# A change to a kernel

A Trainium2 kernel in raw Bass. Each change is traced through the code before it is run; then its result is given, and at the end why.

## The inputs

From the reference program:

~~~python
kernel_name = 'mk_conv_preact_d4_conv_nhwc256_r4_08f536'
~~~

The reference program's inputs, by name, type and shape:

~~~text
x: float32 [8, 16, 16, 64]
L0_conv_weight: float32 [144, 16, 16]
L0_conv_bias: float32 [16, 16]
L0_conv_gamma: float32 [16]
L0_conv_beta: float32 [16]
L0_conv_alpha: float32 [1]
L1_conv_Wq: float32 [64, 64]
L1_conv_Wk: float32 [64, 64]
L1_conv_Wv: float32 [64, 64]
L1_conv_w_lr: float32 [64]
L1_conv_w_forget: float32 [64]
L1_conv_w_eta: float32 [64]
L1_conv_w1_0: float32 [64, 128]
L1_conv_w2_0: float32 [128, 64]
L1_conv_w1_1: float32 [64, 128]
L1_conv_w2_1: float32 [128, 64]
L2_conv_W_qkv: float32 [192, 64]
L3_conv_in_w: float32 [64, 192]
L3_conv_in_b: float32 [192]
L3_conv_out_w: float32 [64, 64]
L3_conv_out_b: float32 [64]
L3_conv_gamma: float32 [64]
L3_conv_beta: float32 [64]
~~~

## The kernel

This version passes the check below. Parts that the changes do not touch are left out, as marked.

~~~python
from contextlib import ExitStack
import numpy as np
import concourse.bass as bass
from concourse import mybir
F32 = mybir.dt.float32
BF16 = mybir.dt.bfloat16
ALU = mybir.AluOpType
ACT = mybir.ActivationFunctionType
AX_X = mybir.AxisListType.X
B, H, W, C = 8, 16, 16, 64
BH, J = 2, 4
HW = H * W
POS = J * HW
NT = 2 * POS
P = 128
E1 = 128
NS = H
TOK = B * W
NK = 9
PADW = H + 6
NHD = 8
BANK = 512
GEPS = 1e-5
GC = 0.044715
GS = float(np.sqrt(2.0 / np.pi))
EXP_PARTS = ((0, 4), (4, NK))
# ... lines 27 to 33 stand in the diff
def _const_layout():
    at = 0
    for name, width in (("ident", P), ("pair_half", P), ("sum16", P), ("ones64", P), ("dup64", P),
# ... lines 37 to 40 left out
    return at
NCONST = _const_layout()
PARAM_COLS = {}
# ... lines 44 to 50 stand in the diff
        at += width
    return at
NPARAM = _param_layout()
def conv_attn_scan_kernel(nc, xs_d, band_d, const_d, param_d, out_d):
    ctx = ExitStack()
    with ctx:
        def sb(name, shape):
            return ctx.enter_context(nc.sbuf_tensor(name, shape, F32))
        sems = {}
        def sem(name):
            if name not in sems:
                sems[name] = ctx.enter_context(nc.semaphore(name))
            return sems[name]
        ps = ctx.enter_context(nc.psum_tensor("ps", [P, 8, BANK], F32))
# ... lines 65 to 67 left out
        def cst(name, rows=P):
            a, b = CONST_COLS[name]
            return const[0:rows, a:b]
        def par(name):
            a, b = PARAM_COLS[name]
            return param[:, a:b]
        ident = cst("ident")
# ... lines 75 to 103 left out
        xc = sb("xc", [P, POS])
# ... lines 105 to 114 left out
        k_now = sb("k_now", [P, P])
        v_neg = sb("v_neg", [P, NS * TOK])
        silu_ex = sb("silu_ex", [P, NT])
        gates = sb("gates", [6, POS])
        gsum = sb("gsum", [6, J * NS])
        vals = sb("vals", [6, J * NS])
        eta_e = sb("eta_e", [P, NS * 8])
        keep_e = sb("keep_e", [P, NS * 8])
        eta_d = sb("eta_d", [P, NS * J])
        keep_d = sb("keep_d", [P, NS * J])
        lrn = sb("lrn", [P, NS])
        we = mem_cols(3, 8 * C)
        w10 = mem_cols(J * E1)
        wd = mem_cols(3, J * E1)
        qe = mem_cols(3, 8 * C)
        q10 = mem_cols(J * E1)
        tok_lr = mem_cols(4, P)
        tok_raw = mem_cols(4, P)
        dz0_tok = mem_cols(P)
        dh_tok = mem_cols(P)
        mem_cols(BANK + 2 * P)
        zero = sb("zero", [P, BANK])
        zero_bf = zero[:, 0:BANK // 2].bitcast(BF16)
        act_u = sb("act_u", [P, 2, P])
# ... lines 139 to 144 stand in the diff
        z_t0 = sb("z_t0", [P, 2, P])
        h1bd = sb("h1bd", [P, P])
        k_inv = sb("k_inv", [P, 2 * J * BH])
        q_inv = sb("q_inv", [P, 2 * J * BH])
        rbd = sb("rbd", [P, P])
        dhbd = sb("dhbd", [P, P])
# ... lines 151 to 157 stand in the diff
        hf = sb("hf", [P, POS])
        xh = sb("xh", [P, POS])
        aq = kraw
# ... lines 161 to 164 left out
        att = att_cols(NK, P)
        rs = att_cols(P)
        attx = (qraw, qt)
# ... lines 168 to 178 stand in the diff
        ROW = W * (H + 1)
        mem_again, att_again, conv_again = carve(arena_mem), carve(arena_att), carve(arena_conv)
        lam = mem_again(B * ROW)
        inp = mem_again(B * ROW)
        sw = mem_again(B * ROW)
        rw = att_again(B * ROW)
        lam_b = att_again(HW * (B + 1))
        inp_b = att_again(HW * (B + 1))
        fb = conv_again(HW * (B + 1))
        rb = sb("rb", [P, HW * (B + 1)])
        tot = conv_again(NT)
        xrow = mem_again(2, J, P)
        sig_i = v_neg
        silu = silu_ex
        rest = kbd
# ... lines 194 to 200 left out
        xo = xh[:, :].rearrange("p (q j n) -> p q j n", q=2, j=J)
        NWC = 4
        def seq_w(buf, lo, hi):
            return buf[:, :].rearrange("p (b w s) -> p b s w", w=W, s=H + 1)[:, lo:hi, 1:H + 1, :]
        def seq_b(buf, n):
            return buf[:, :].rearrange("p (w h s) -> p s h w", w=W, h=H)[:, 1 + 2 * n:3 + 2 * n]
        def seqs_b(buf, wc):
            n = W // NWC * H * (B + 1)
            return buf[:, wc * n:(wc + 1) * n]
        def bhw(ap, n=B):
            return ap.rearrange("p (b h w) -> p b h w", b=n, h=H)
# ... lines 212 to 214 left out
        block = ctx.enter_context(nc.Block())
        @block.sync
        def _(sp):
# ... lines 218 to 221 left out
            for q, half_ready in enumerate(("xo_ready", "xo_last")):
                sp.wait_ge(sem(half_ready), 1)
                sp.dma_start(out_d[:, q, :, :], xo[:, q, :, :]).then_inc(sem("out_done"), 16)
            sp.wait_ge(sem("out_done"), 32)
        @block.gpsimd
        def _(pool):
            pool.memset(zero[:, :], 0.0).then_inc(sem("pool_set"), 1)
            pool.memset(inv512[:, :], 1.0 / 512.0).then_inc(sem("pool_set"), 1)
            pool.memset(xpad[:, :, :, :], 0.0).then_inc(sem("pool_set"), 1)
            pool.memset(k_all[:, :], 0.0).then_inc(sem("pool_set"), 1)
            pool.memset(v_neg[:, :], 0.0).then_inc(sem("pool_set"), 1)
            pool.memset(kpad[:, :, :, :], 0.0).then_inc(sem("pool_set"), 1)
            pool.memset(vpad[:, :, :, :], 0.0).then_inc(sem("pool_set"), 1)
# ... lines 235 to 310 stand in the diff
            act.activation(sq[:, :, :], xs[:, :, :], ACT.Square).then_inc(sem("sq0"), 1)
            act.wait_ge(sem("const_in"), 16)
            act.wait_ge(sem("gvar0"), 1)
            act.activation(gst[:, 3, :], gst[:, 2, :], ACT.Sqrt, bias=cst("eps")).then_inc(sem("gstd0"), 1)
            act.wait_ge(sem("cvar"), 1)
            act.activation(csm[:, 2, :], csm[:, 1, :], ACT.Sqrt, bias=cst("eps")).then_inc(sem("cstd"), 1)
            act.wait_ge(sem("caff"), 1)
            for m in range(2):
                act.activation(relu_p[:, m, :], ps[:, m, :], ACT.Relu, bias=csm[:, 5, m:m + 1],
                               scale=csm[:, 4, m:m + 1]).then_inc(sem("relu"), 1)
                act.activation(relu_n[:, m, :], ps[:, m, :], ACT.Relu, bias=csm[:, 7, m:m + 1],
                               scale=csm[:, 6, m:m + 1]).then_inc(sem("relu"), 1)
            act.wait_ge(sem("x1_tp"), 1)
            for n in (1, 0):
                if n == 0:
                    act.wait_ge(sem("bn_part"), 2)
                act.activation(xc[:, n * BANK:(n + 1) * BANK], ps[:, 2 + n, :], ACT.Copy).then_inc(sem("x1_ready"), 1)
            act.wait_ge(sem("nvar"), 1)
            act.activation(nsm[:, 2, :], nsm[:, 1, :], ACT.Sqrt, bias=cst("eps")).then_inc(sem("nstd"), 1)
# ... lines 330 to 337 left out
            act.activation(k_inv[:, :], ps[:, 0, 0:2 * J * BH], ACT.Sqrt).then_inc(sem("kq_norm"), 1)
            act.wait_ge(sem("kq_done"), 2)
            act.activation(sq[:, :, :], ps[:, 4:6, :], ACT.Square).then_inc(sem("kq_sq"), 1)
            act.wait_ge(sem("pool_set"), POOL_SET["bd"])
            act.wait_ge(sem("v_done"), 1)
            for b2 in range(BH):
                act.activation(v_neg[:, :].rearrange("p (t j g w) -> p g t j w", t=NS, j=J, g=BH)[64 * b2:64 * b2 + 64, b2],
                               psf[64 * b2:64 * b2 + 64, 6 * BANK:8 * BANK].rearrange("p (j t w) -> p t j w", j=J, t=NS),
                               ACT.Copy, scale=-1.0).then_inc(sem("v_ready"), 1)
            act.activation(qraw[:, :], psf[:, 4 * BANK:6 * BANK], ACT.Copy).then_inc(sem("qraw"), 1)
            act.wait_ge(sem("kq_sum"), 2)
            act.activation(q_inv[:, :], ps[:, 0, 2 * J * BH:4 * J * BH], ACT.Sqrt).then_inc(sem("kq_norm"), 1)
            act.preload_act_table_set("gelu_apprx_tanh_and_others")
            act.wait_ge(sem("kbd_ready"), 1)
            act.activation(k_now[:, :], k_all[:, 0:P], ACT.Copy).then_inc(sem("k_now"), 1)
            with act.Fori(0, NS) as t:
                def hidden(i, done, ready, squared):
                    act.wait_ge(sem(done), t + 1)
                    act.activation(act_u[:, i, :], ps[:, 4, P * i:P * i + P], ACT.Gelu_apprx_tanh).then_inc(sem(ready), 1)
                    act.activation(z_sq[:, i, :], ps[:, 4, P * i:P * i + P], ACT.Square).then_inc(sem(squared), 1)
                def tanh(i, out, y, th):
                    act.wait_ge(sem(y), t + 1)
# ... lines 360 to 386 stand in the diff
            for i in range(2):
                for n in range(4):
                    act.wait_ge(sem("zf_done"), 4 * i + n + 1)
# ... lines 390 to 396 stand in the diff
            act.wait_ge(sem("aqkv_done"), 3)
            act.activation(vpad[:, :, 3:3 + H, 3:3 + W], bhw(psf[:, 4 * BANK:6 * BANK], J), ACT.Copy).then_inc(sem("av_ready"), 1)
            dph_scale = float((C // NHD) ** -0.5)
            for half, (first, end) in enumerate(EXP_PARTS):
                act.wait_ge(sem("sub_ready"), half + 1)
                act.activation(ex[:, first * P:end * P], att[:, first:end, :].rearrange("p k n -> p (k n)"), ACT.Exp,
                               scale=dph_scale).then_inc(sem("exp_done"), 1)
            def spread_heads(n, slot):
                if n >= 2:
                    act.wait_ge(sem("att_tp"), n - 1)
                act.activation(attx[n % 2][:, :].rearrange("p (h d) -> p h d", d=C // NHD),
                               psf[:, 6 * BANK + slot * P:6 * BANK + (slot + 1) * P].unsqueeze(2).broadcast_to([P, P, C // NHD]),
                               ACT.Copy).then_inc(sem("attx_ready"), 1)
# ... lines 410 to 416 left out
            act.wait_ge(sem("pool_set"), POOL_SET["scan"])
# ... lines 418 to 420 left out
                   .then_inc(sem("lam_ready"), 1)
# ... lines 422 to 427 left out
                   .then_inc(sem("lam_ready"), 1)
                act.activation(seq_b(lam_b, n), bhw(ps[:, n, :], 2), ACT.Sigmoid, bias=par("scan_b")[:, 0:1])\
                   .then_inc(sem("lam_b"), 1)
            for n in range(4):
                act.wait_ge(sem("inp_ready"), n + 1)
                act.activation(seq_b(inp_b, n), seq_w(inp, 2 * n, 2 * n + 2), ACT.Copy).then_inc(sem("inp_b"), 1)
# ... lines 434 to 450 left out
        def _(dve):
            linked = [0]
            def link(ins):
                linked[0] += 1
                ins.then_inc(sem("dve_link"), 1)
                dve.wait_ge(sem("dve_link"), linked[0])
# ... lines 457 to 465 left out
            dve.wait_ge(sem("pool_set"), POOL_SET["xpad"])
# ... lines 467 to 502 left out
            def group_norm(n):
                for j in (2, 3, 0, 1) if n == 2 else range(J):
                    if n == 2 and j == 0:
                        dve.wait_ge(sem("x3_ready"), 1)
# ... lines 507 to 524 left out
                link(dve.tensor_copy(nsm[:, 0:2, :], ps[:, NORM_BANK[n], 0:2 * J].rearrange("p (s j) -> p s j", s=2)))
                link(dve.tensor_tensor(nsm[:, 3, :], nsm[:, 0, :], nsm[:, 0, :], ALU.mult))
                dve.tensor_tensor(nsm[:, 1, :], nsm[:, 1, :], nsm[:, 3, :], ALU.subtract).then_inc(sem("nvar"), 1)
                dve.wait_ge(sem("nstd"), n + 1)
                link(dve.reciprocal(nsm[:, 5, :], nsm[:, 2, :]))
                for j in range(J):
# ... lines 531 to 543 stand in the diff
               .then_inc(sem("vals"), 1)
            dve.wait_ge(sem("kq_norm"), 1)
            link(dve.tensor_scalar(k_inv[:, :], k_inv[:, :], 1e-12, None, ALU.max))
            link(dve.reciprocal(k_inv[:, :], k_inv[:, :]))
            dve.tensor_copy(nrm[:, :].rearrange("p (n c) -> p n c", c=C),
                            k_inv[:, :].unsqueeze(2).broadcast_to([P, 2 * J * BH, C])).then_inc(sem("k_spread"), 1)
            dve.wait_ge(sem("pool_set"), POOL_SET["bd"])
# ... lines 551 to 562 left out
            for i, buf in ((0, eta_d), (1, keep_d)):
                dve.tensor_copy(buf[:, :].rearrange("p (t j) -> p j t", t=NS),
                                ps[:, 1, 256 + 64 * i:320 + 64 * i].rearrange("p (j t) -> p j t", j=J))
            dve.tensor_copy(lrn[:, :], ps[:, 1, 384:384 + NS]).then_inc(sem("coef_ready"), 1)
            dve.wait_ge(sem("kq_norm"), 2)
            link(dve.tensor_scalar(q_inv[:, :], q_inv[:, :], 1e-12, None, ALU.max))
            link(dve.reciprocal(q_inv[:, :], q_inv[:, :]))
# ... lines 570 to 595 stand in the diff
                    dve.scalar_tensor_tensor(z_y[:, i, :], z_sq[:, i, :], 1.0 / GC, ps[:, 4, P * i:P * i + P], ALU.add, ALU.mult)\
                       .then_inc(sem(y), 1)
# ... lines 598 to 612 stand in the diff
                dve.scalar_tensor_tensor(dz0_tok[:, :], tok_raw[:, 2, :], -2.0, ps[:, 5, 3 * P:4 * P], ALU.add, ALU.mult)\
# ... lines 614 to 629 stand in the diff
            dve.tensor_scalar(wme[:, 2, :], wms[:, 2, :], 1.0 / B, None, ALU.mult).then_inc(sem("wm_sum"), 1)
            dve.wait_ge(sem("hf_done"), 1)
            dve.tensor_tensor(hf[:, :], psf[:, 4 * BANK:6 * BANK], qt[:, :], ALU.add).then_inc(sem("hf_ready"), 1)
            dve.wait_ge(sem("hf_ready"), 1)
            link(dve.tensor_tensor(xh[:, :], xc[:, :], hf[:, :], ALU.add))
            dve.wait_ge(sem("hf_done"), 2)
            link(dve.tensor_tensor(xc[:, :], psf[:, 6 * BANK:8 * BANK], xh[:, :], ALU.add))
            group_norm(1)
            dve.tensor_scalar(wout[0:C, :], par("out_w")[0:C, 0:C], par("ln_gamma")[0:C], None, ALU.mult).then_inc(sem("wout"), 1)
            dve.wait_ge(sem("pool_set"), POOL_SET["kv"] - 1)
            dve.wait_ge(sem("aqkv_done"), 1)
            dve.tensor_copy(kpad[:, :, 3:3 + H, 3:3 + W], bhw(psf[:, 2 * BANK:4 * BANK], J)).then_inc(sem("ak_ready"), 1)
            dve.wait_ge(sem("ak_ready"), 1)
            dve.wait_ge(sem("aqkv_done"), 2)
            def gate_chunk(wc):
                n = W // NWC
                dve.wait_ge(sem("og_ready"), 4)
                dve.wait_ge(sem("sum_done"), wc + 1)
# ... lines 648 to 666 left out
                    dve.wait_ge(sem("odd_sum"), n // 2 - 1)
# ... lines 668 to 670 left out
                dve.tensor_tensor(bhw(out, J), bhw(att_cols_of(n), J), shifted(vpad, n), ALU.mult).then_inc(sem("pv_ready"), 1)
            def add_even(n):
                dve.wait_ge(sem("pv_ready"), n + 1)
# ... lines 674 to 686 left out
            dve.wait_ge(sem("odd_sum"), NK // 2)
# ... lines 688 to 690 left out
                dve.tensor_tensor(acc[:, half], acc[:, half], att_cols_of(NK)[:, half], ALU.mult).then_inc(sem("pv_ready"), 1)
            dve.wait_ge(sem("pv_ready"), NK + 2)
# ... lines 693 to 695 left out
            dve.tensor_scalar(forget_neg[:, :], par("scan_b")[:, 0:1], -1.0, None, ALU.mult)
# ... lines 697 to 706 left out
                dve.scalar_tensor_tensor(silu[:, cols], ps[:, 4 + n, :], par("scan_b")[:, 1:2], sig_i[:, cols], ALU.add, ALU.mult)\
                   .then_inc(sem("silu"), 1)
            def scan_along_h(n):
                rows = slice(2 * n * ROW, 2 * (n + 1) * ROW)
                dve.wait_ge(sem("lam_ready"), 2 * n + 1)
                dve.wait_ge(sem("inp_ready"), n + 1)
                dve.tensor_tensor_scan(sw[:, rows], lam[:, rows], inp[:, rows], 0.0, ALU.mult, ALU.add)
                dve.tensor_tensor_scan(rw[:, rows][:, ::-1], lam[:, rows][:, ::-1], inp[:, rows][:, ::-1], 0.0, ALU.mult, ALU.add)\
                   .then_inc(sem("scan_w"), 1)
# ... lines 716 to 720 left out
            dve.wait_ge(sem("lam_b"), 4)
            dve.wait_ge(sem("inp_b"), 4)
# ... lines 723 to 725 left out
                dve.tensor_tensor_scan(r[:, ::-1], la[:, ::-1], x[:, ::-1], 0.0, ALU.mult, ALU.add).then_inc(sem("scan_b"), 1)
            dve.wait_ge(sem("scan_b"), NWC)
# ... lines 728 to 741 left out
                dve.tensor_tensor(o, pr, rstd, ALU.mult).then_inc(sem("scaled_out"), 1)
            dve.wait_ge(sem("scaled_out"), 2)
            dve.tensor_tensor(xo[:, 1], xo[:, 1], xrow[:, 1], ALU.add).then_inc(sem("xo_last"), 1)
        @block.tensor
        def _(pe):
# ... lines 747 to 749 left out
            def fill(bank, col, n, times=1):
                for _ in range(times):
                    pe.matmul(ps[:, bank, col:col + n], zero_bf[:, 0:P], zero_bf[:, 0:n], start=True, stop=True, skip_group_check=True)
            pe.wait_ge(sem("pool_set"), POOL_SET["zero"])
            keep_warm(0, 7)
            pe.wait_ge(sem("pool_set"), POOL_SET["inv512"])
# ... lines 756 to 805 left out
            project(4, par("wq"), xn).then_inc(sem("kq_done"), 1)
# ... lines 807 to 812 left out
            def turn_all(at, src):
                for i in range(2 * J):
                    mm = pe.transpose(psf[:, at * BANK + i * P:at * BANK + (i + 1) * P], src[:, i * P:(i + 1) * P], ident)
# ... lines 816 to 823 left out
            pe.wait_ge(sem("kq_norm"), 1)
            for part in range(4):
                fill(0, 64, BANK - 64)
                mm = square_sums(2 * J * BH, range(2 * part, 2 * part + 2))
            mm.then_inc(sem("kq_sum"), 1)
            pe.wait_ge(sem("vals"), 1)
            for i, gate in ((0, 2), (1, 1)):
# ... lines 831 to 834 left out
                pe.matmul(ps[:, 1, 256 + 64 * i:320 + 64 * i], cst("half_sel", 6)[:, i * P:(i + 1) * P], vals[:, :], start=True, stop=True)
            for j in range(J):
                mm = pe.matmul(ps[:, 1, 384:384 + NS], cst("tok_sel", 6)[:, j * P:(j + 1) * P], vals[:, j * NS:(j + 1) * NS],
                               start=(j == 0), stop=(j == J - 1))
            mm.then_inc(sem("coef_ps"), 1)
            pe.wait_ge(sem("v_ready"), 2)
# ... lines 841 to 854 stand in the diff
                    for j in pairs:
                        for h in range(2):
                            mm = pe.matmul(ps[64 * h:64 * h + 64, bank, col + 32 * j:col + 32 * j + 32],
                                           w[:, P * j + 64 * h:P * j + 64 * h + 64], x[:, 32 * j:32 * j + 32], start=True, stop=True)
                    return mm
                def by_image(bank, col, w, x):
                    for j in range(J):
                        for g in range(BH):
                            n = 32 * j + W * g
# ... lines 864 to 955 stand in the diff
            pe.wait_ge(sem("qt_ready"), 1)
            def up(w, src, i):
                for n in range(4):
                    bh, half = n // 2, n % 2
# ... lines 960 to 963 left out
            def down(w, bank, i):
                for n in range(4):
                    bh, half = n // 2, n % 2
                    pe.wait_ge(sem("uf_ready"), 4 * i + n + 1)
                    mm = pe.matmul(ps[64 * bh:64 * bh + 64, bank + half, :], w, uf[:, n * BANK:(n + 1) * BANK], start=True, stop=True)
                mm.then_inc(sem("hf_done"), 1)
            pe.wait_ge(sem("w11_new"), NS + 1)
# ... lines 971 to 978 stand in the diff
            keep_warm(7, 5)
            pe.wait_ge(sem("hf_ready"), 1)
            up(w11m, hf, 1)
# ... lines 982 to 985 left out
            project(2, par("attn_k"), xn, 1).then_inc(sem("aqkv_done"), 1)
            project(0, par("attn_q"), xn).then_inc(sem("aqkv_done"), 1)
            project(4, par("attn_v"), xn).then_inc(sem("aqkv_done"), 1)
            for n in range(NK):
# ... lines 990 to 992 left out
                for half in range(2):
                    for i in range(J):
                        mm = pe.matmul(psf[32 * i:32 * i + 32, 2 * BANK + n * P:2 * BANK + (n + 1) * P],
# ... lines 996 to 1008 left out
                    pe.wait_ge(sem("pv_ready"), n - 2)
# ... lines 1010 to 1015 left out
            pe.wait_ge(sem("pv_ready"), NK)
            keep_warm(6, 16)
            pe.wait_ge(sem("x3_ready"), 1)
# ... lines 1019 to 1045 left out
                    pe.wait_ge(sem("silu"), 2)
                    keep_warm(4, 8)
                pe.wait_ge(sem("lam_b"), n + 1)
                feature(2, n, n)
            pe.wait_ge(sem("silu"), 4)
# ... lines 1051 to 1055 left out
                pe.wait_ge(sem("pool_sum"), bp + 1)
# ... lines 1057 to 1062 left out
                    pe.wait_ge(sem("pool_sum"), B // 2 + wc + 1)
# ... lines 1064 to 1077 left out
    def put(name, value):
        a, b = CONST_COLS[name]
        v = np.asarray(value, np.float32).reshape(-1, b - a)
        c[:v.shape[0], a:b] = v
# ... lines 1082 to 1091 left out
    half = np.zeros((6, 2, BH, 64), np.float32)
# ... lines 1093 to 1104 left out
    for half in range(2):
# ... lines 1106 to 1113 left out
def kernel(x, L0_conv_weight, L0_conv_bias, L0_conv_gamma, L0_conv_beta, L0_conv_alpha, L1_conv_Wq, L1_conv_Wk, L1_conv_Wv,
# ... lines 1115 to 1126 left out
    def put(name, value):
        a, b = PARAM_COLS[name]
        blk[:, a:b] = np.asarray(value).reshape(P, b - a)
    def rows16(v):
        return np.repeat(np.asarray(v).reshape(2, 8), 16, axis=1).T
    def twice(m):
        return np.concatenate([np.asarray(m)] * 2, axis=0)
    put("conv_bias", np.asarray(L0_conv_bias).reshape(2, P).T)
    put("conv_gamma", rows16(L0_conv_gamma))
    put("conv_beta", rows16(L0_conv_beta))
    put("conv_alpha", np.broadcast_to(np.asarray(L0_conv_alpha), (P, 1)))
    put("wk", _block_diag(np.asarray(L1_conv_Wk)))
# ... lines 1139 to 1146 stand in the diff
    hd = np.repeat(np.arange(C), 2)
    he = (np.arange(C).reshape(-1, 1, 2).repeat(2, axis=1)).reshape(-1)
    pick = (2 * C + hd, he, C + hd)
    put("scan_w", twice(np.concatenate([np.asarray(L3_conv_in_w)[:, s] for s in pick], axis=1)))
    put("scan_b", np.stack([np.asarray(L3_conv_in_b)[s] for s in pick], axis=1))
    put("out_w", _block_diag(np.asarray(L3_conv_out_w)))
# ... lines 1153 to 1163 left out
~~~

## The check

Each version is built for the chip and then run in the instruction-level simulator with its race detector on. The run must end, and the outputs must be finite and agree with the reference within bounds. A version can fail by a data race, a semaphore race, a deadlock, NaN or inf, wrong values, a read of memory that it has not written, or a refusal by the build. The simulator fills memory that was never written with NaN and refuses most reads of bytes that still belong to an earlier tile. The race detector takes semaphore waits and drains, with what follows from them, as order. Queue order serves between TensorE's matmuls and transposes, except in the row-tile case below; on another engine it does not order a compute instruction's write after an earlier compute instruction's read, whatever the distance. It also counts as data races, when nothing orders them, two engines on one PSUM bank and 32-partition quadrant, reads included; two matmuls from different row tiles of one tiling mode into one bank and quadrant; and two Pool instructions in which different Q7 cores both read or both write the same 16 partitions, the cores being counted from each operand's start partition. A wait on an engine's compute instruction covers its earlier compute instructions. Most reads of SBUF or PSUM bytes last written under another tensor's name are refused, padding included.

## Change 1, to the kernel above

~~~diff
--- before.py
+++ after.py
@@ -27,7 +27,7 @@
 NORM_BANK = (7, 7, 5)
 UP_BANKS = ((0, 1, 3, 7), (0, 1, 2, 3))
 POOL_SET = {"zero": 1, "inv512": 2, "xpad": 3, "bd": 5, "kv": 7, "scan": 11}
-MOMENTUM = ((0, BANK // 2), (0, 0), (2, BANK // 2), (2, 0))
+ROWS_HIDDEN = (0, 2)
 GRAD_SCALE = 2.0 / (W * C)
 MAX_LR = 0.1
 CONST_COLS = {}
@@ -44,7 +44,7 @@
 def _param_layout():
     at = 0
     for name, width in (("conv_bias", 2), ("conv_gamma", 2), ("conv_beta", 2), ("conv_alpha", 1), ("wk", P), ("wv", P),
-                        ("wq", P), ("gates", 6), ("mats_e", 3 * C), ("w1_0", E1), ("attn_q", P),
+                        ("wq", P), ("gates", 6), ("mats_e", 2 * C), ("w1_0", E1), ("w1_1", E1), ("attn_q", P),
                         ("attn_k", P), ("attn_v", P), ("scan_w", 3 * P), ("scan_b", 3), ("out_w", P), ("out_b", 1),
                         ("ln_gamma", 1), ("ln_beta", 1)):
         PARAM_COLS[name] = (at, at + width)
@@ -139,6 +139,7 @@
         z_sq = sb("z_sq", [P, 2, P])
         z_y = sb("z_y", [P, 2, P])
         z_g = sb("z_g", [P, 2, P])
+        w11 = wd[:, 1, :]
         z_e = sb("z_e", [P, 2, P])
         z_f = sb("z_f", [P, 2, P])
         z_p = sb("z_p", [P, 2, P])
@@ -151,7 +152,6 @@
         dz1 = sb("dz1", [P, P])
         wme = sb("wme", [P, 3, C])
         wms = sb("wms", [P, 3, C])
-        w11s = sb("w11s", [P, 2, C])
         w10m = sb("w10m", [P, E1])
         w11m = sb("w11m", [P, E1])
         uf = sb("uf", [P, NT])
@@ -168,11 +168,10 @@
         ex = silu_ex[:, 0:NK * P]
         acc = hf
         prod = (prod2[:, 0], prod2[:, 1], uf[:, 0:POS], uf[:, POS:2 * POS])
-        def momentum(m, pairs=slice(0, 2)):
-            bank, col = MOMENTUM[m]
-            return ps[:, bank + pairs.start:bank + pairs.stop, col:col + BANK // 2]
-        def two_banks(buf):
-            return buf.rearrange("p (b n) -> p b n", b=2)
+        def momentum(m, pairs=slice(0, J)):
+            return ps[:, pairs, P * m:P * m + P]
+        def by_pair(buf):
+            return buf.rearrange("p (j n) -> p j n", n=P)
         th1 = ps[:, 4, P:2 * P]
         def acc_half(i):
             return slice(i * POS // 2, (i + 1) * POS // 2)
@@ -235,76 +234,40 @@
             pool.wait_ge(sem("coef_ready"), 1)
             pool.sem_inc(sem("pool_past"), 1)
             with pool.Fori(0, NS) as t:
-                def kept_part(m, new):
+                def kept_hidden(m, new):
                     pool.wait_ge(sem(new), t + 1)
                     pool.sem_inc(sem("pool_past"), 1)
                     pool.tensor_tensor(qe[:, m, :].rearrange("p (b d) -> p b d", b=8),
                                        we[:, m, :].rearrange("p (b d) -> p b d", b=8),
                                        keep_e[:, bass.ts(t, 8)].unsqueeze(2).broadcast_to([P, 8, C]),
                                        ALU.mult).then_inc(sem("kept_" + new), 1)
+                def kept_channels(kept, w, new, count):
+                    pool.wait_ge(sem(new), count)
+                    pool.sem_inc(sem("pool_past"), 1)
+                    pool.tensor_tensor(by_pair(kept), by_pair(w), keep_d[:, bass.ts(t, J)].unsqueeze(2).broadcast_to([P, J, E1]),
+                                       ALU.mult).then_inc(sem("kept_" + new), 1)
                 def slope_factor(i, squared, ready, done):
                     pool.wait_ge(sem(squared), t + 1)
                     pool.sem_inc(sem("pool_past"), 1)
                     pool.tensor_scalar(z_e[:, i, :], z_sq[:, i, :], 6.0 * GC * GS, 2.0 * GS, ALU.mult, ALU.add).then_inc(sem("pool_link"), 1)
                     pool.wait_ge(sem(ready), t + 1)
-                    pool.wait_ge(sem("pool_link"), 5 * t + 3 * i + 1)
+                    pool.wait_ge(sem("pool_link"), 5 * t + 2 * i + 1)
                     pool.tensor_tensor(z_f[:, i, :], z_e[:, i, :], act_u[:, i, :], ALU.mult).then_inc(sem("pool_link"), 1)
-                    pool.wait_ge(sem("pool_link"), 5 * t + 3 * i + 2)
+                    pool.wait_ge(sem("pool_link"), 5 * t + 2 * i + 2)
                     pool.sem_inc(sem("pool_past"), 1)
-                    pool.tensor_scalar(z_g[:, i, :], z_f[:, i, :], -1.0, None, ALU.add).then_inc(sem(done), 1)
-                kept_part(1, "w11_new")
-                pool.wait_ge(sem("w10_new"), 2 * t + 2)
-                pool.sem_inc(sem("pool_past"), 1)
-                pool.tensor_tensor(q10[:, :].rearrange("p (j e) -> p j e", j=J), w10[:, :].rearrange("p (j e) -> p j e", j=J),
-                                   keep_d[:, bass.ts(t, J)].unsqueeze(2).broadcast_to([P, J, E1]),
-                                   ALU.mult).then_inc(sem("kept_w10_new"), 1)
+                    pool.tensor_scalar(z_g[:, i, :], z_f[:, i, :], 1.0, -1.0, ALU.mult, ALU.add).then_inc(sem(done), 1)
                 slope_factor(0, "z0_sq", "u0_ready", "factor0")
+                slope_factor(1, "z1_sq", "u1_ready", "factor1")
                 pool.wait_ge(sem("tanh0"), t + 1)
                 pool.sem_inc(sem("pool_past"), 1)
-                pool.tensor_scalar(z_t0[:, 1, :], z_t0[:, 0, :], -1.0, None, ALU.add).then_inc(sem("pool_link"), 1)
+                pool.tensor_scalar(z_t0[:, 1, :], z_t0[:, 0, :], 1.0, -1.0, ALU.mult, ALU.add).then_inc(sem("pool_link"), 1)
                 pool.wait_ge(sem("factor0"), t + 1)
-                pool.wait_ge(sem("pool_link"), 5 * t + 3)
+                pool.wait_ge(sem("pool_link"), 5 * t + 5)
                 pool.tensor_tensor(z_p[:, 0, :], z_t0[:, 1, :], z_g[:, 0, :], ALU.mult).then_inc(sem("slope0"), 1)
-                pool.wait_ge(sem("slope0"), t + 1)
-                slope_factor(1, "z1_sq", "u1_ready", "factor1")
-                kept_part(0, "w20_new")
-                kept_part(2, "w21_new")
-            def separators(buf, length):
-                pool.memset(buf[:, :].rearrange("p (n s) -> p n s", s=length + 1)[:, :, 0], 0.0).then_inc(sem("pool_set"), 1)
-            pool.wait_ge(sem("hf_done"), 2)
-            separators(lam, H)
-            separators(inp, H)
-            for n in range(1, NK, 2):
-                pool.wait_ge(sem("pv_ready"), n + 1)
-                if n > 1:
-                    pool.wait_ge(sem("odd_sum"), n // 2)
-                pool.tensor_tensor(prod[0], prod[0], prod[1 + n // 2 % 2], ALU.add).then_inc(sem("odd_sum"), 1)
-            pool.wait_ge(sem("pv_ready"), NK + 1)
-            pool.tensor_tensor(xc[:, acc_half(0)], acc[:, acc_half(0)], xc[:, acc_half(0)], ALU.add).then_inc(sem("x3_ready"), 1)
-            pool.wait_ge(sem("pv_ready"), NK + 2)
-            separators(lam_b, B)
-            separators(inp_b, B)
-            def scan_input(n):
-                pool.wait_ge(sem("silu"), n + 1)
-                pool.wait_ge(sem("lam_ready"), 2 * n + 2)
-                pool.tensor_tensor(seq_w(inp, 2 * n, 2 * n + 2), bhw(rest)[:, 2 * n:2 * n + 2], bhw(silu)[:, 2 * n:2 * n + 2],
-                                   ALU.mult).then_inc(sem("inp_ready"), 1)
-            def both_along_h(n):
-                cols = slice(2 * n * ROW, 2 * (n + 1) * ROW)
-                pool.wait_ge(sem("scan_w"), n + 1)
-                pool.tensor_tensor(sw[:, cols], sw[:, cols], rw[:, cols], ALU.add).then_inc(sem("pool_sum"), 1)
-            for n in range(3):
-                scan_input(n)
-            both_along_h(0)
-            scan_input(3)
-            for n in range(1, 4):
-                both_along_h(n)
-            for wc in range(NWC - 2):
-                pool.wait_ge(sem("scan_b"), wc + 1)
-                pool.tensor_tensor(seqs_b(fb, wc), seqs_b(fb, wc), seqs_b(rb, wc), ALU.add).then_inc(sem("pool_sum"), 1)
-            pool.wait_ge(sem("scaled_out"), 1)
-            pool.tensor_tensor(xo[:, 0], xo[:, 0], xrow[:, 0], ALU.add).then_inc(sem("xo_ready"), 1)
-        @block.scalar
+                kept_channels(q10, w10, "w10_new", 2 * t + 2)
+                kept_hidden(0, "w20_new")
+                kept_channels(qe[:, 1, :], w11, "w11_new", t + 1)
+                kept_hidden(2, "w21_new")
         def _(act):
             act.preload_act_table_set("sqrt_and_others")
             act.wait_ge(sem("x_in"), 16)
@@ -360,27 +323,27 @@
                     act.activation(out, z_y[:, i, :], ACT.Tanh, scale=GS * GC).then_inc(sem(th), 1)
                 def turned(m, tp, cp, scale=1.0):
                     act.wait_ge(sem(tp), t + 1)
-                    act.activation(wd[:, m, :], ps[:, 6, :], ACT.Copy, scale=scale).then_inc(sem(cp), 1)
+                    act.activation(we[:, 1, :] if m == 1 else wd[:, m, :], ps[:, 6, :], ACT.Copy, scale=scale).then_inc(sem(cp), 1)
                 def evicted(out, bank, col, done, ready):
                     act.wait_ge(sem(done), t + 1)
                     act.activation(out, ps[:, bank, col:col + P], ACT.Copy).then_inc(sem(ready), 1)
                 hidden(0, "z0_done", "u0_ready", "z0_sq")
-                turned(1, "w11_tp", "w11_d")
+                evicted(h1bd[:, :], 5, 0, "h1_ps", "h1_ready")
+                turned(0, "w20_tp", "w20_d", -0.5)
+                hidden(1, "z1_done", "u1_ready", "z1_sq")
                 tanh(0, z_t0[:, 0, :], "y0", "tanh0")
-                evicted(h1bd[:, :], 5, 0, "h1_ps", "h1_ready")
                 turned(2, "w21_tp", "w21_d", -0.5)
-                hidden(1, "z1_done", "u1_ready", "z1_sq")
-                evicted(rbd[:, :], 5, P, "h2_ps", "r_ready")
+                evicted(rbd[:, :], 5, 0, "h2_ps", "r_ready")
                 tanh(1, th1, "y1", "tanh1")
+                turned(1, "w11_tp", "w11_e")
                 act.wait_ge(sem("lr_tp"), t + 1)
                 act.activation(tok_lr[:, :, :], ps[:, 7, :].rearrange("p (s n) -> p s n", s=4), ACT.Copy,
                                scale=lrn[:, bass.ds(t, 1)]).then_inc(sem("tok_lr"), 1)
-                turned(0, "w20_tp", "w20_d", -0.5)
                 evicted(dhbd[:, :], 4, 3 * P, "dh1_ps", "dh1_ready")
                 act.wait_ge(sem("raw_tp"), t + 1)
-                act.activation(tok_raw[:, 0:3, :], ps[:, 7, 0:3 * P].rearrange("p (s n) -> p s n", s=3), ACT.Copy)\
+                act.activation(tok_raw[:, 0:3, :], ps[:, 6, 0:3 * P].rearrange("p (s n) -> p s n", s=3), ACT.Copy)\
                    .then_inc(sem("tok_raw"), 1)
-                evicted(dh_tok[:, :], 6, 0, "dh1_tp", "dh_tok")
+                evicted(dh_tok[:, :], 7, 0, "dh1_tp", "dh_tok")
                 act.activation(k_now[:, :], k_all[:, bass.ds(t * P + P, P)], ACT.Copy).then_inc(sem("k_now"), 1)
             act.wait_ge(sem("wm_tp"), 1)
             act.activation(w10m[:, :], ps[:, 6, 0:E1], ACT.Copy, scale=1.0 / B).then_inc(sem("wm_ready"), 1)
@@ -390,7 +353,7 @@
                     act.activation(uf[:, n * BANK:(n + 1) * BANK], ps[:, UP_BANKS[i][n], :], ACT.Gelu_apprx_tanh).then_inc(sem("uf_ready"), 1)
                 if i == 0:
                     act.wait_ge(sem("wm_tp"), 2)
-                    act.activation(w11m[:, :], ps[:, 6, 0:E1], ACT.Copy).then_inc(sem("wm_ready"), 1)
+                    act.activation(w11m[:, :], ps[:, 6, 0:E1], ACT.Copy, scale=1.0 / B).then_inc(sem("wm_ready"), 1)
             act.wait_ge(sem("nvar"), 2)
             act.activation(nsm[:, 2, :], nsm[:, 1, :], ACT.Sqrt, bias=cst("eps")).then_inc(sem("nstd"), 1)
             act.wait_ge(sem("pool_set"), POOL_SET["kv"])
@@ -531,13 +494,11 @@
                     dve.tensor_scalar(xn[:, j * HW:(j + 1) * HW], xc[:, j * HW:(j + 1) * HW], nsm[:, 0, j:j + 1],
                                       nsm[:, 5, j:j + 1], ALU.subtract, ALU.mult).then_inc(sem("xn_ready"), 1)
             group_norm(0)
-            for m, new in ((1, "w11_new"), (0, "w20_new"), (2, "w21_new")):
-                w_or_kept = qe if m == 2 else we
-                dve.tensor_copy(w_or_kept[:, m, :].rearrange("p (b d) -> p b d", b=8),
-                                par("mats_e")[:, m * C:(m + 1) * C].unsqueeze(1).broadcast_to([P, 8, C]))\
-                   .then_inc(sem("kept_" + new if m == 2 else new), 1)
-            dve.tensor_copy(w10[:, :].rearrange("p (j e) -> p j e", j=J), par("w1_0").unsqueeze(1).broadcast_to([P, J, E1]))\
-               .then_inc(sem("w10_new"), 2)
+            for n, buf, done in ((0, we[:, 0, :], "w20_new"), (1, qe[:, 2, :], "kept_w21_new")):
+                dve.tensor_copy(buf.rearrange("p (b d) -> p b d", b=8),
+                                par("mats_e")[:, n * C:(n + 1) * C].unsqueeze(1).broadcast_to([P, 8, C])).then_inc(sem(done), 1)
+            dve.tensor_copy(by_pair(w11), par("w1_1").unsqueeze(1).broadcast_to([P, J, E1])).then_inc(sem("w11_new"), 1)
+            dve.tensor_copy(by_pair(w10), par("w1_0").unsqueeze(1).broadcast_to([P, J, E1])).then_inc(sem("w10_new"), 2)
             dve.wait_ge(sem("gate_sig"), 1)
             link(dve.tensor_reduce(gsum[:, :], gates[:, :].rearrange("p (n w) -> p n w", w=W), AX_X, ALU.add))
             dve.tensor_scalar(vals[:, :], gsum[:, :], cst("gate_scale", 6)[:, 0:1], cst("gate_scale", 6)[:, 1:2], ALU.mult, ALU.add)\
@@ -570,26 +531,26 @@
             dve.tensor_copy(hf[:, :].rearrange("p (n c) -> p n c", c=C),
                             q_inv[:, :].unsqueeze(2).broadcast_to([P, 2 * J * BH, C])).then_inc(sem("q_spread"), 1)
             dve.wait_ge(sem("coef_ready"), 1)
-            for grad in ("g21", "m_zero"):
-                dve.wait_ge(sem(grad), 1)
+            dve.wait_ge(sem("g21"), 1)
             def updated(m, new, grad, count):
                 dve.wait_ge(sem(grad), count)
                 dve.wait_ge(sem("kept_" + new), count)
-                dve.tensor_tensor(two_banks(we[:, m, :]), momentum(m), two_banks(qe[:, m, :]), ALU.add).then_inc(sem(new), 1)
+                dve.tensor_tensor(by_pair(w11 if m == 1 else we[:, m, :]), momentum(m), by_pair(qe[:, m, :]), ALU.add)\
+                   .then_inc(sem(new), 1)
             def updated_w10(half, count):
                 dve.wait_ge(sem("g10"), count)
                 dve.wait_ge(sem("kept_w10_new"), count)
                 cols = slice(half * BANK // 2, (half + 1) * BANK // 2)
-                dve.tensor_tensor(w10[:, cols], momentum(3, slice(half, half + 1)), q10[:, cols], ALU.add).then_inc(sem("w10_new"), 1)
+                dve.tensor_tensor(by_pair(w10[:, cols]), momentum(3, slice(2 * half, 2 * half + 2)), by_pair(q10[:, cols]), ALU.add)\
+                   .then_inc(sem("w10_new"), 1)
             with dve.Fori(0, NS) as t:
                 def mom_scale(m):
                     v = momentum(m)
-                    if m < 3:
-                        v = v.rearrange("p b (i d) -> p b i d", d=C)
-                        eta = eta_e[:, bass.ts(t, 8)].rearrange("p (b i) -> p b i", b=2).unsqueeze(3).broadcast_to([P, 2, 4, C])
+                    if m in ROWS_HIDDEN:
+                        v = v.rearrange("p j (g d) -> p j g d", d=C)
+                        eta = eta_e[:, bass.ts(t, 8)].rearrange("p (j g) -> p j g", j=J).unsqueeze(3).broadcast_to([P, J, BH, C])
                     else:
-                        v = v.rearrange("p b (i e) -> p b i e", e=E1)
-                        eta = eta_d[:, bass.ts(t, J)].rearrange("p (b i) -> p b i", b=2).unsqueeze(3).broadcast_to([P, 2, 2, E1])
+                        eta = eta_d[:, bass.ts(t, J)].unsqueeze(2).broadcast_to([P, J, E1])
                     dve.tensor_tensor(v, v, eta, ALU.mult).then_inc(sem("scaled"), 1)
                 def arg(i, squared, y):
                     dve.wait_ge(sem(squared), t + 1)
@@ -598,15 +559,15 @@
                 arg(0, "z0_sq", "y0")
                 updated(2, "w21_new", "g21", t + 1)
                 mom_scale(1)
+                arg(1, "z1_sq", "y1")
                 mom_scale(2)
-                arg(1, "z1_sq", "y1")
-                mom_scale(3)
                 dve.wait_ge(sem("factor1"), t + 1)
                 dve.wait_ge(sem("tanh1"), t + 1)
                 dve.scalar_tensor_tensor(z_p[:, 1, :], th1, -1.0, z_g[:, 1, :], ALU.add, ALU.mult).then_inc(sem("slope1"), 1)
                 dve.wait_ge(sem("slope1"), t + 1)
                 dve.wait_ge(sem("du1_done"), t + 1)
                 dve.scalar_tensor_tensor(dz1[:, :], z_p[:, 1, :], -2.0, ps[:, 5, 2 * P:3 * P], ALU.add, ALU.mult).then_inc(sem("dz1_ready"), 1)
+                mom_scale(3)
                 mom_scale(0)
                 dve.wait_ge(sem("tok_raw"), t + 1)
                 dve.wait_ge(sem("du0_done"), t + 1)
@@ -614,16 +575,14 @@
                    .then_inc(sem("dz0_ready"), 1)
                 updated_w10(0, t + 1)
                 updated_w10(1, t + 1)
-                updated(1, "w11_new", "g20", t + 1)
                 updated(0, "w20_new", "g20", t + 1)
+                updated(1, "w11_new", "g11", t + 1)
             updated(2, "w21_new", "g21", NS + 1)
             dve.wait_ge(sem("qraw"), 1)
             dve.wait_ge(sem("inv_tp"), 2)
             dve.tensor_tensor(qt[:, :], qraw[:, :], psf[:, 4 * BANK:6 * BANK], ALU.mult).then_inc(sem("qt_ready"), 1)
-            dve.wait_ge(sem("w11_new"), NS + 1)
             dve.wait_ge(sem("w20_new"), NS + 1)
-            link(dve.tensor_reduce(wms[:, 0:2, :], we[:, 0:2, :].rearrange("p m (b d) -> p m d b", b=8), AX_X, ALU.add))
-            dve.tensor_scalar(w11s[:, :, :], wms[:, 1, :].unsqueeze(1).broadcast_to([P, 2, C]), 1.0 / B, None, ALU.mult)
+            link(dve.tensor_reduce(wms[:, 0, :], we[:, 0, :].rearrange("p (b d) -> p d b", b=8), AX_X, ALU.add))
             dve.tensor_scalar(wme[:, 0, :], wms[:, 0, :], 1.0 / B, None, ALU.mult).then_inc(sem("wm_sum"), 1)
             dve.wait_ge(sem("w21_new"), NS + 1)
             link(dve.tensor_reduce(wms[:, 2, :], we[:, 2, :].rearrange("p (b d) -> p d b", b=8), AX_X, ALU.add))
@@ -841,14 +800,11 @@
             pe.wait_ge(sem("qraw"), 1)
             keep_warm(6, 3)
             pe.wait_ge(sem("kbd_ready"), 1)
-            for bank in (2, 3):
+            pe.wait_ge(sem("kq_norm"), 2)
+            pe.wait_ge(sem("coef_ready"), 1)
+            for bank in range(J):
                 mm = pe.matmul(ps[:, bank, :], zero_bf[:, 0:P], zero_bf[:, :], start=True, stop=True)
             mm.then_inc(sem("g21"), 1)
-            pe.wait_ge(sem("kq_norm"), 2)
-            pe.wait_ge(sem("coef_ready"), 1)
-            for bank in (0, 1):
-                mm = pe.matmul(ps[:, bank, :], zero_bf[:, 0:P], zero_bf[:, :], start=True, stop=True)
-            mm.then_inc(sem("m_zero"), 1)
             pe.wait_ge(sem("pool_set"), POOL_SET["bd"])
             with pe.Fori(0, NS) as t:
                 def by_halves(bank, col, w, x, pairs=range(J)):
@@ -864,92 +820,82 @@
                             mm = pe.matmul(ps[64 * g:64 * g + 64, bank, col + n:col + n + W], w[:, P * j + 64 * g:P * j + 64 * g + 64],
                                            x[:, n:n + W], start=False, stop=True, skip_group_check=True)
                     return mm
-                def begin(bank, col, x):
-                    pe.matmul(ps[:, bank, col:col + P], ident, x, start=True, stop=False, skip_group_check=True)
+                def plus(bank, col, x, start):
+                    pe.matmul(ps[:, bank, col:col + P], ident, x, start=start, stop=False, skip_group_check=True)
                 def turn(bank, col, x):
                     return pe.transpose(ps[:, bank, col:col + P], x, ident)
-                def turn_weights(m):
+                def turn_weights(w):
                     for j in range(J):
-                        mm = turn(6, P * j, we[:, m, P * j:P * j + P])
+                        mm = turn(6, P * j, w[:, P * j:P * j + P])
                     return mm
-                def gradient(m, j, left, right):
-                    bank, col = MOMENTUM[m]
-                    col += P * (j % 2)
-                    return pe.matmul(ps[:, bank + j // 2, col:col + P], left[32 * j:32 * j + 32, :], right[32 * j:32 * j + 32, :],
-                                     start=False, stop=False, skip_group_check=True)
+                def gradient(m, left, right):
+                    for j in range(J):
+                        mm = pe.matmul(ps[:, j, P * m:P * m + P], left[32 * j:32 * j + 32, :], right[32 * j:32 * j + 32, :],
+                                       start=False, stop=False, skip_group_check=True)
+                    return mm
                 pe.wait_ge(sem("k_now"), t + 1)
+                plus(5, 0, k_now[:, :], True)
+                turn(7, 3 * P, k_now[:, :])
+                fill(7, 0, 3 * P, 2)
                 pe.wait_ge(sem("w10_new"), 2 * t + 1)
                 by_halves(4, 0, w10, k_now, (0, 1))
                 pe.wait_ge(sem("w10_new"), 2 * t + 2)
                 by_halves(4, 0, w10, k_now, (2, 3)).then_inc(sem("z0_done"), 1)
-                pe.wait_ge(sem("w11_new"), t + 1)
-                turn_weights(1).then_inc(sem("w11_tp"), 1)
-                begin(5, 0, k_now[:, :])
-                turn(7, 3 * P, k_now[:, :])
+                fill(7, 0, 3 * P, 2)
                 pe.wait_ge(sem("w20_new"), t + 1)
                 pe.wait_ge(sem("u0_ready"), t + 1)
                 by_image(5, 0, we[:, 0, :], act_u[:, 0, :]).then_inc(sem("h1_ps"), 1)
                 turn(7, 0, act_u[:, 0, :])
-                pe.wait_ge(sem("w11_d"), t + 1)
-                pe.wait_ge(sem("w21_new"), t + 1)
-                turn_weights(2).then_inc(sem("w21_tp"), 1)
+                turn_weights(we[:, 0, :]).then_inc(sem("w20_tp"), 1)
+                pe.wait_ge(sem("w11_new"), t + 1)
                 pe.wait_ge(sem("y0"), t + 1)
                 pe.wait_ge(sem("h1_ready"), t + 1)
-                by_halves(4, P, wd[:, 1, :], h1bd).then_inc(sem("z1_done"), 1)
+                by_halves(4, P, w11, h1bd).then_inc(sem("z1_done"), 1)
+                plus(5, 0, v_neg[:, bass.ts(t, P)], False)
+                pe.wait_ge(sem("w20_d"), t + 1)
+                pe.wait_ge(sem("w21_new"), t + 1)
+                turn_weights(we[:, 2, :]).then_inc(sem("w21_tp"), 1)
+                pe.wait_ge(sem("u1_ready"), t + 1)
+                by_image(5, 0, we[:, 2, :], act_u[:, 1, :]).then_inc(sem("h2_ps"), 1)
                 turn(7, P, h1bd[:, :])
-                begin(5, P, v_neg[:, bass.ts(t, P)])
-                pe.matmul(ps[:, 5, P:2 * P], ident, h1bd[:, :], start=False, stop=False, skip_group_check=True)
-                pe.wait_ge(sem("u1_ready"), t + 1)
-                by_image(5, P, we[:, 2, :], act_u[:, 1, :]).then_inc(sem("h2_ps"), 1)
                 pe.wait_ge(sem("w21_d"), t + 1)
-                turn_weights(0).then_inc(sem("w20_tp"), 1)
+                turn_weights(w11).then_inc(sem("w11_tp"), 1)
                 pe.wait_ge(sem("r_ready"), t + 1)
                 by_halves(5, 2 * P, wd[:, 2, :], rbd).then_inc(sem("du1_done"), 1)
                 turn(7, 2 * P, rbd[:, :]).then_inc(sem("lr_tp"), 1)
+                pe.wait_ge(sem("w11_e"), t + 1)
+                turn(6, 0, act_u[:, 1, :])
                 pe.wait_ge(sem("slope1"), t + 1)
-                begin(4, 3 * P, rbd[:, :])
+                fill(4, 2 * P, P, 2)
+                plus(4, 3 * P, rbd[:, :], True)
                 pe.wait_ge(sem("dz1_ready"), t + 1)
                 by_image(4, 3 * P, we[:, 1, :], dz1).then_inc(sem("dh1_ps"), 1)
+                turn(6, P, dz1[:, :])
+                pe.wait_ge(sem("slope0"), t + 1)
+                turn(6, 2 * P, z_p[:, 0, :]).then_inc(sem("raw_tp"), 1)
                 pe.wait_ge(sem("tok_lr"), t + 1)
-                turn(7, 0, act_u[:, 1, :])
-                turn(7, P, dz1[:, :])
-                pe.wait_ge(sem("slope0"), t + 1)
-                turn(7, 2 * P, z_p[:, 0, :]).then_inc(sem("raw_tp"), 1)
-                pe.wait_ge(sem("w20_d"), t + 1)
+                fill(7, P, 3 * P)
                 pe.wait_ge(sem("dh1_ready"), t + 1)
+                turn(7, 0, dhbd[:, :]).then_inc(sem("dh1_tp"), 1)
                 for j in range(J):
                     mm = pe.matmul(ps[32 * j:32 * j + 32, 5, 3 * P:4 * P], dhbd[:, 32 * j:32 * j + 32], wd[:, 0, P * j:P * j + P],
                                    start=True, stop=True)
                 mm.then_inc(sem("du0_done"), 1)
-                turn(6, 0, dhbd[:, :]).then_inc(sem("dh1_tp"), 1)
                 u0_lr, h1_lr, r_lr, k_lr = (tok_lr[:, i, :] for i in range(4))
-                u1_raw, dz1_raw = tok_raw[:, 0, :], tok_raw[:, 1, :]
                 pe.wait_ge(sem("tok_raw"), t + 1)
                 pe.wait_ge(sem("scaled"), 4 * t + 4)
-                gradient(1, 0, dz1_raw, h1_lr)
-                gradient(1, 2, dz1_raw, h1_lr)
-                gradient(2, 1, u1_raw, r_lr)
-                gradient(2, 3, u1_raw, r_lr).then_inc(sem("pe_round"), 1)
-                pe.wait_ge(sem("pe_round"), 2 * t + 1)
-                gradient(1, 1, dz1_raw, h1_lr)
-                gradient(1, 3, dz1_raw, h1_lr).then_inc(sem("g11"), 1)
-                gradient(2, 0, u1_raw, r_lr)
-                gradient(2, 2, u1_raw, r_lr).then_inc(sem("g21"), 1)
+                gradient(1, h1_lr, tok_raw[:, 1, :]).then_inc(sem("g11"), 1)
+                gradient(2, tok_raw[:, 0, :], r_lr).then_inc(sem("g21"), 1)
+                pe.wait_ge(sem("dh_tok"), t + 1)
+                gradient(0, u0_lr, dh_tok).then_inc(sem("g20"), 1)
                 pe.wait_ge(sem("dz0_ready"), t + 1)
-                pe.wait_ge(sem("dh_tok"), t + 1)
-                gradient(3, 0, k_lr, dz0_tok)
-                gradient(3, 2, k_lr, dz0_tok)
-                gradient(0, 1, u0_lr, dh_tok)
-                gradient(0, 3, u0_lr, dh_tok).then_inc(sem("pe_round"), 1)
-                pe.wait_ge(sem("pe_round"), 2 * t + 2)
-                gradient(3, 1, k_lr, dz0_tok)
-                gradient(3, 3, k_lr, dz0_tok).then_inc(sem("g10"), 1)
-                gradient(0, 0, u0_lr, dh_tok)
-                gradient(0, 2, u0_lr, dh_tok).then_inc(sem("g20"), 1)
+                gradient(3, k_lr, dz0_tok).then_inc(sem("g10"), 1)
             pe.wait_ge(sem("w10_new"), 2 * NS + 2)
-            for j in range(J):
-                mm = pe.matmul(ps[:, 6, 0:E1], cst("dup64"), w10[:, j * E1:(j + 1) * E1], start=(j == 0), stop=(j == J - 1))
-            mm.then_inc(sem("wm_tp"), 1)
+            def mean_of_images(w):
+                for j in range(J):
+                    mm = pe.matmul(ps[:, 6, 0:E1], cst("dup64"), w[:, j * E1:(j + 1) * E1], start=(j == 0), stop=(j == J - 1))
+                return mm
+            mean_of_images(w10).then_inc(sem("wm_tp"), 1)
             pe.wait_ge(sem("q_spread"), 1)
             turn_all(4, hf).then_inc(sem("inv_tp"), 1)
             pe.wait_ge(sem("wm_ready"), 1)
@@ -971,8 +917,8 @@
             pe.wait_ge(sem("w20_new"), NS + 1)
             pe.wait_ge(sem("w21_new"), NS + 1)
             up(w10m, qt, 0)
+            mean_of_images(w11).then_inc(sem("wm_tp"), 1)
             pe.wait_ge(sem("wm_sum"), 1)
-            pe.transpose(ps[:, 6, 0:E1], w11s[:, :, :].rearrange("p g d -> p (g d)"), ident).then_inc(sem("wm_tp"), 1)
             down(wme[:, 0, :], 4, 0)
             pe.wait_ge(sem("wm_sum"), 2)
             pe.wait_ge(sem("wm_ready"), 2)
@@ -1139,8 +1085,9 @@
     put("wv", _block_diag(np.asarray(L1_conv_Wv)))
     put("wq", _block_diag(np.asarray(L1_conv_Wq)))
     put("gates", _block_diag(np.stack([np.asarray(L1_conv_w_lr), np.asarray(L1_conv_w_forget), np.asarray(L1_conv_w_eta)], axis=1)))
-    put("mats_e", np.concatenate([np.asarray(L1_conv_w2_0), np.asarray(L1_conv_w1_1).T, np.asarray(L1_conv_w2_1)], axis=1))
+    put("mats_e", np.concatenate([np.asarray(L1_conv_w2_0), np.asarray(L1_conv_w2_1)], axis=1))
     put("w1_0", twice(L1_conv_w1_0))
+    put("w1_1", twice(L1_conv_w1_1))
     wqkv = np.asarray(L2_conv_W_qkv).reshape(3, C, C)
     for n, name in enumerate(("attn_q", "attn_k", "attn_v")):
         put(name, _block_diag(wqkv[n].T))
~~~

### Trace

1. The hunks in the diff's order.
   - Constants: `MOMENTUM` goes, `ROWS_HIDDEN = (0, 2)` comes.
   - Param layout: `mats_e` shrinks from 3C to 2C, and `w1_1` is added with width 128.
   - Buffers: `w11 = wd[:, 1, :]` is added and `w11s` removed. `momentum(m)` becomes `ps[:, 0:4, P*m:P*m+P]`, and `two_banks` becomes `by_pair`.
   - Pool: `kept_hidden`, `kept_channels` and new `pool_link` numbers. Everything after the Pool loop is removed, down to and including `@block.scalar`.
   - Scalar body: a new order of evictions, `w11_e`, `w20_d` with scale -0.5, and `raw_tp` moved to bank 6.
   - DVE: new initial copies, new `updated`, `mom_scale` and update order, and a reduced weight sum.
   - PE: zeroing of banks 0-3, new loop order, `gradient` without `pe_round`, and `mean_of_images`.
   - Host: puts for `mats_e` and `w1_1`.

2. Layout and operands. Params grow by 384 - 320 + 0 = 64 fp32 columns, which is 256 bytes. `w11s` frees 2 x 64 x 4 = 512 bytes. The host writes `w1_1` through `twice(L1_conv_w1_1)`, shape [128, 128], into 128 columns. `wd` is made by `mem_cols(3, J * E1)`, so `wd[:, 1, :]` has 512 columns and `by_pair` splits it into 4 x 128. This fits.

3. Is the new momentum layout sound against row tiles? `gradient` for pair j reads partitions 32j..32j+31 and writes bank j. For j=0 all four matrices use row tile 0 and bank 0, and for j=3 all use row tile 96 and bank 3. Two different row tiles never share a bank here, so `pe_round` is not needed. The PSUM page of the Trainium skill requires that separation or synchronization between the row tiles. The flags are start=False onto zeroed banks, whose bits were set by the zero matmuls.

4. Does DVE read banks 0-3 while PE still writes them? Near its end, trip t runs `updated_w10(0, t + 1)`, which waits for `g10` at t+1, and that is PE's last gradient of the trip. `updated(0)`, `updated(1)` and the next trip's `updated(2)` come after it on DVE. PE's next gradients wait for `scaled` at 4t+4. For t=0 that is 4, and for t=15 it is 64. The order closes.

5. Pool link values. At t=0, `slope_factor(0)` waits for 1 and 2 and produces both. `slope_factor(1)` waits for 3 and 4 and produces both, and the tanh line produces 5 and waits for 5. At t=15 the base is 75 and the last is 80. Five increments per trip match the multiplier of 5.

6. Initial counts. DVE gives `w20_new` 1, `kept_w21_new` 1, `w11_new` 1 and `w10_new` 2. Pool's first waits are `w10_new` >= 2, `w20_new` >= 1 and `w11_new` >= 1. `w21_new` becomes 1 from `updated(2)`, which waits for `g21` >= 1 and is given that by the four zero matmuls. These counts agree, provided the engines that feed them run.

7. The Pool hunk again. The new text after `kept_hidden(2, "w21_new")` is directly `def _(act):`, at the indentation of the kernel's body. The minus lines include `-        @block.scalar`, and no plus line restores it. Is the function registered in some other way? The decorator is the only printed mechanism by which `_` reaches an engine, as with `@block.sync`, `@block.gpsimd` and `@block.tensor`. Without it, `def _(act)` is a plain definition that the next `def _(dve)` rebinds. Python accepts this, and no call is printed. The ScalarE stream is therefore empty.

8. What follows for the other engines? Only the scalar body increments `sq0`, `gstd0`, `cstd`, `relu`, `x1_ready`, `nstd`, `kq_norm`, `v_ready`, `k_now` and `u0_ready`. PE has `pe.wait_ge(sem("kq_norm"), 1)` and `pe.wait_ge(sem("v_ready"), 2)`. DVE has `dve.wait_ge(sem("nstd"), n + 1)` in `group_norm(0)` and `dve.wait_ge(sem("kq_norm"), 1)`. With no ScalarE instruction those values stay 0. DVE cannot get past `nstd` >= 1 at the latest, so it never gives `coef_ready`. Pool then stops at `pool.wait_ge(sem("coef_ready"), 1)` before its loop.

9. Is there a second, independent stop? The removed Pool tail held the four `separators` calls, which bring `pool_set` from 7 to 11, and the `odd_sum`, `x3_ready`, `inp_ready`, `pool_sum` and `xo_ready` increments. The memsets in the Pool prologue number seven: zero, inv512, xpad, k_all, v_neg, kpad and vpad. So `pool_set` would end at 7 against `POOL_SET["scan"]` = 11. DVE still waits for `odd_sum` at `NK // 2` = 4 and for `x3_ready` in `group_norm(2)`, and PE waits for `pool_sum` and `x3_ready`. Sync waits for `xo_ready` >= 1 before the first output DMA. Nothing printed increments it now. Even with a scalar stream, the run could not finish.

10. Could another failure come sooner? The engines do little before stopping, such as memsets on Pool, input DMAs and PE fills over zeros, in code the change does not touch. The new PE, DVE and Pool loop bodies are never reached. Missing Python names were checked: `two_banks`, `MOMENTUM`, `w11s` and `begin` have no remaining use in the printed lines, though omitted lines cannot be checked. A build refusal for a semaphore that is waited on and never incremented is possible, but no shown line supports it.

11. Weighing. The layout and counts of the redesigned loop close on the traced points. The lost `@block.scalar` and the lost Pool tail each leave waits that nothing can meet, on every schedule. The forecast is a hang: DVE, PE and Pool stop at waits fed by ScalarE, and sync waits for ever on `xo_ready`.

Verdict before the run: it deadlocks (chance of passing: 3 in 100).

### Result

The version deadlocked.

~~~text
DeadlockException: Deadlock detected!
simulate(): machine quiescent with 49 timeline(s) still parked — deadlock:
  core 0 I-1287: parked on SemWait { wait: SyncWait { sync_type: semaphore, id: 97, ant_name: Some("barrier_Pool_Activation_PE_DVE_SP_release"), wait_mode: sem_ge_imm, wait_value: Some(1), wait_reg: None }, receive_overhead_ns: 4 }
  core 0 I-148: parked on SemWait { wait: SyncWait { sync_type: semaphore, id: 127, ant_name: Some("gsum0"), wait_mode: sem_ge_imm, wait_value: Some(1), wait_reg: None }, receive_overhead_ns: 7 }
  core 0 I-560: parked on SemWait { wait: SyncWait { sync_type: semaphore, id: 209, ant_name: Some("sq0"), wait_mode: sem_ge_imm, wait_value: Some(1), wait_reg: None }, receive_overhead_ns: 29 }
[cut]
~~~

## Trying a fix

Steps 7 to 9 found this. The printed wait on `sq0` >= 1 fits step 8: no ScalarE stream increments it; the `gsum0` wait is likely downstream. A repair must restore `@block.scalar` and the Pool tail, which the redesign needs unchanged, at the place they were cut.

~~~diff
--- before.py
+++ after.py
@@ -269,4 +269,40 @@
                 kept_channels(qe[:, 1, :], w11, "w11_new", t + 1)
                 kept_hidden(2, "w21_new")
+            def separators(buf, length):
+                pool.memset(buf[:, :].rearrange("p (n s) -> p n s", s=length + 1)[:, :, 0], 0.0).then_inc(sem("pool_set"), 1)
+            pool.wait_ge(sem("hf_done"), 2)
+            separators(lam, H)
+            separators(inp, H)
+            for n in range(1, NK, 2):
+                pool.wait_ge(sem("pv_ready"), n + 1)
+                if n > 1:
+                    pool.wait_ge(sem("odd_sum"), n // 2)
+                pool.tensor_tensor(prod[0], prod[0], prod[1 + n // 2 % 2], ALU.add).then_inc(sem("odd_sum"), 1)
+            pool.wait_ge(sem("pv_ready"), NK + 1)
+            pool.tensor_tensor(xc[:, acc_half(0)], acc[:, acc_half(0)], xc[:, acc_half(0)], ALU.add).then_inc(sem("x3_ready"), 1)
+            pool.wait_ge(sem("pv_ready"), NK + 2)
+            separators(lam_b, B)
+            separators(inp_b, B)
+            def scan_input(n):
+                pool.wait_ge(sem("silu"), n + 1)
+                pool.wait_ge(sem("lam_ready"), 2 * n + 2)
+                pool.tensor_tensor(seq_w(inp, 2 * n, 2 * n + 2), bhw(rest)[:, 2 * n:2 * n + 2], bhw(silu)[:, 2 * n:2 * n + 2],
+                                   ALU.mult).then_inc(sem("inp_ready"), 1)
+            def both_along_h(n):
+                cols = slice(2 * n * ROW, 2 * (n + 1) * ROW)
+                pool.wait_ge(sem("scan_w"), n + 1)
+                pool.tensor_tensor(sw[:, cols], sw[:, cols], rw[:, cols], ALU.add).then_inc(sem("pool_sum"), 1)
+            for n in range(3):
+                scan_input(n)
+            both_along_h(0)
+            scan_input(3)
+            for n in range(1, 4):
+                both_along_h(n)
+            for wc in range(NWC - 2):
+                pool.wait_ge(sem("scan_b"), wc + 1)
+                pool.tensor_tensor(seqs_b(fb, wc), seqs_b(fb, wc), seqs_b(rb, wc), ALU.add).then_inc(sem("pool_sum"), 1)
+            pool.wait_ge(sem("scaled_out"), 1)
+            pool.tensor_tensor(xo[:, 0], xo[:, 0], xrow[:, 0], ALU.add).then_inc(sem("xo_ready"), 1)
+        @block.scalar
         def _(act):
             act.preload_act_table_set("sqrt_and_others")
~~~

The ScalarE body is registered again, and Pool supplies `pool_set` 8 to 11, `odd_sum`, `x3_ready`, `inp_ready`, `pool_sum` and `xo_ready` as in the passing kernel. No tensor is added. The new loop now runs for the first time; its waits, PSUM banks and weight copies close on the printed lines. The main risk is a race there that the hang hid, for instance where `slope0` lost its Pool wait, though the loop's later waits seem to order it. Chance of passing: 83 in 100.

The patched version passed the check.

The pass confirms that the redesigned loop runs race-free and agrees with the reference once both deleted parts are back; the patched version was not run on a chip. The patch cures the fault: it undoes only the deletion and leaves the new layout, Pool order and gradients in place, giving up nothing of them. The decorator and the tail were restored in one hunk, so no run shows the tail's loss alone to hang.

## Why change 1 failed

The deciding rule comes from the code: in the printed lines a body reaches an engine only through its `@block` decorator, and a wait needs its increments. Before the change the decorator registered the scalar body, and the Pool tail fed the later waits. A chip would hang too, since the Trainium skill's "Debugging Trainium Hangs" names unsatisfiable semaphore waits as a usual cause.

The trace in hindsight. The forecast of a deadlock was right, and step 7 decided it, with step 8 listing `sq0`, on which the message shows an instruction parked.

Step 11 is false in "DVE, PE and Pool stop at waits fed by ScalarE": Pool stops at `coef_ready`, which the DVE line `dve.tensor_copy(lrn[:, :], ps[:, 1, 384:384 + NS]).then_inc(sem("coef_ready"), 1)` increments, as step 8 itself implies.

Step 9's second fault is real in the printed code, and the patched version lacks it because the tail is back. The result settles step 10's doubt about a build refusal: the simulator ran. Steps 3 to 6 are supported by the pass of the patched version, which keeps the redesigned loop. The feeder of `gsum0` lies in left-out lines.

To carry over. Where a diff removes lines from an engine's body, check that every semaphore they incremented still has a source for its remaining waits, and, where the cut reaches the end of the body, that the next body's `@block` decorator survives.
